# A change to a kernel

A Trainium2 kernel in raw Bass. Each change is traced through the code before it is run; then its result is given, and at the end why.

## The inputs

From the reference program:

~~~python
kernel_name = 'mk_seq_preln_d1_jaxref_r8_d914cf'
_drawn_inputs = setup_inputs
def setup_inputs(seed: int=0):
    np.random.seed(seed)
    _w = jnp.asarray
    def _L0_attn_setup():
        import jax, jax.numpy as jnp
        import numpy as np
        N_HEADS = 16
        HEAD_DIM = 64
        DIM = 128
        BATCH = 2
        SEQ = 256
        key = jax.random.key(seed)
        ks = jax.random.split(key, 6)
        hd = N_HEADS * HEAD_DIM
        scale_in = 1.0 / np.sqrt(DIM)
        scale_out = 1.0 / np.sqrt(hd)
        return {'x': jax.random.normal(ks[0], (BATCH, SEQ, DIM), dtype=jnp.float32), 'Wq': jax.random.normal(ks[1], (DIM, hd), dtype=jnp.float32) * scale_in, 'Wk': jax.random.normal(ks[2], (DIM, hd), dtype=jnp.float32) * scale_in, 'Wv': jax.random.normal(ks[3], (DIM, hd), dtype=jnp.float32) * scale_in, 'Wo': jax.random.normal(ks[4], (hd, DIM), dtype=jnp.float32) * scale_out, 'bo': jnp.zeros((DIM,), dtype=jnp.float32)}
    _L0_attn_in = _L0_attn_setup()
    def _L0_ffn_setup():
        import jax, jax.numpy as jnp
        import numpy as np
        NUM_EXPERTS = 160
        TOP_K = 8
        ROUTED_SCALE = 2.5
        HIDDEN = 128
        INTER = 64
        key = jax.random.key(seed)
        ks = jax.random.split(key, 7)
        B, S = (1, 256)
        return {'hidden_states': jax.random.normal(ks[0], (B, S, HIDDEN), dtype=jnp.float32), 'router_w': jax.random.normal(ks[1], (NUM_EXPERTS, HIDDEN), dtype=jnp.float32) * 0.02, 'expert_bias': jnp.zeros((NUM_EXPERTS,), dtype=jnp.float32), 'w_gate': jax.random.normal(ks[2], (NUM_EXPERTS, INTER, HIDDEN), dtype=jnp.float32) * 0.02, 'w_down': jax.random.normal(ks[3], (NUM_EXPERTS, HIDDEN, INTER), dtype=jnp.float32) * 0.02, 'w_gate_shared': jax.random.normal(ks[4], (INTER, HIDDEN), dtype=jnp.float32) * 0.02, 'w_down_shared': jax.random.normal(ks[5], (HIDDEN, INTER), dtype=jnp.float32) * 0.02}
    _L0_ffn_in = _L0_ffn_setup()
    _d = {'L0_attn_x': _L0_attn_in['x'], 'L0_attn_Wq': _L0_attn_in['Wq'], 'L0_attn_Wk': _L0_attn_in['Wk'], 'L0_attn_Wv': _L0_attn_in['Wv'], 'L0_attn_Wo': _L0_attn_in['Wo'], 'L0_attn_bo': _L0_attn_in['bo'], 'L0_ffn_router_w': _L0_ffn_in['router_w'], 'L0_ffn_expert_bias': _L0_ffn_in['expert_bias'], 'L0_ffn_w_gate': _L0_ffn_in['w_gate'], 'L0_ffn_w_down': _L0_ffn_in['w_down'], 'L0_ffn_w_gate_shared': _L0_ffn_in['w_gate_shared'], 'L0_ffn_w_down_shared': _L0_ffn_in['w_down_shared']}
    _x0 = _d['L0_attn_x']
    _d['L0_attn_x'] = jax.random.normal(jax.random.fold_in(jax.random.key(seed), 1), (16, 256, 128), dtype=_x0.dtype)
    del _x0
    return _d
def setup_inputs(seed=0):
    import zlib
    import numpy as np
    out = dict(_drawn_inputs(seed))
    spreads = {'L0_attn_bo': (0.0, 0.1), 'L0_ffn_expert_bias': (0.0, 0.578)}
    factors = {'L0_ffn_router_w': 3.685,
     'L0_ffn_w_gate': 3.522,
     'L0_ffn_w_down': 3.508,
     'L0_ffn_w_gate_shared': 3.117,
     'L0_ffn_w_down_shared': 3.07}
    for name, (base, spread) in spreads.items():
        noise = np.random.default_rng([zlib.crc32(name.encode()), seed]).standard_normal(out[name].shape)
        drawn = base * np.exp(spread * noise) if base else spread * noise
        out[name] = jnp.asarray(drawn.astype(out[name].dtype))
    for name, factor in factors.items():
        out[name] = (out[name] * factor).astype(out[name].dtype)
    return out
~~~

## The kernel

This version passes the check below. Parts that the changes do not touch are left out, as marked.

~~~python
import concourse.bass as bass
from concourse import mybir
from contextlib import ExitStack
F32 = mybir.dt.float32
F32R = mybir.dt.float32r
BF16 = mybir.dt.bfloat16
I32 = mybir.dt.int32
U32 = mybir.dt.uint32
ALU = mybir.AluOpType
ACT = mybir.ActivationFunctionType
AX = mybir.AxisListType
P = 128
B, SEQ, D = 16, 256, 128
H, DH = 16, 64
G = H // 2
T = B * SEQ
NT = T // P
TB = SEQ // P
E, INTER, TOPK = 160, 64, 8
ROUTED_SCALE = 2.5
EPS = 1e-5
NSTEP = B * G
NBLK = T * TOPK // P + E
GB = 4
RING = 4
YR = 4
E_EARLY = 90
SEQ_BLK = SEQ * TOPK // P
COMBINE_FROM = 14
NGRP = NBLK // GB
CLEAR = NBLK // 8
BC = -(-NBLK // P)
TURNS = NGRP // RING
# ... lines 34 to 36 left out
SCAT = [3, 4, 3, 3, 3]
SCAT_G = 6
assert sum(SCAT) == TB * TOPK
def build(nc, x, wqT, wkT, wv, wo, bo, rwT, ebias, wgd, wgsT, wdsT, out):
    slot_x = nc.dram_tensor("slot_x", [NBLK * P, D], F32).ap()
    block_y = nc.dram_tensor("block_y", [NBLK * P, D], F32).ap()
    with ExitStack() as ctx:
        def sb(name, shape, dt=F32, at=ctx):
            return at.enter_context(nc.sbuf_tensor(name, shape, dt))
        def sem(name):
            return ctx.enter_context(nc.semaphore(name))
        def wait(eng, s, value):
            if not isinstance(value, int) or value > 0:
                eng.wait_ge(s, value)
# ... lines 51 to 58 left out
        x_res = sb("x_res", [P, NT + TB, D])
# ... lines 60 to 69 left out
        with actx:
            def sa(name, shape, dt=F32):
                return sb(name, shape, dt, actx)
# ... lines 73 to 123 left out
            wsum = sa("wsum", [P, TB])
            wsc = sa("wsc", [P, TB])
            winv = sa("winv", [P, TB])
            m_hi = sa("m_hi", [D, H, D], F32R)
            m_lo = sa("m_lo", [D, H, D], F32R)
            wv_hi = sa("wv_hi", [D, H * DH], F32R)
            wv_lo = sa("wv_lo", [D, H * DH], F32R)
            wo_sb = sa("wo_sb", [P, G, D])
            bo_sb = sa("bo_sb", [P, TB, D])
            xn1 = sa("xn1", [P, TB, D])
            xnT_hi = sa("xnT_hi", [D, SEQ], F32R)
            xnT_lo = sa("xnT_lo", [D, SEQ], F32R)
            key_hi = sa("key_hi", [D, SEQ], F32R)
            key_lo = sa("key_lo", [D, SEQ], F32R)
            y_hi = sa("y_hi", [D, 2, 2, SEQ], F32R)
            y_lo = sa("y_lo", [D, 2, 2, SEQ], F32R)
            v_sb = sa("v_sb", [P, 2, TB, 2, P])
            p_sb = sa("p_sb", [P, 2, 2, TB, SEQ])
            pT_sb = sa("pT_sb", [P, 2, 2, TB, SEQ])
# ... lines 143 to 148 left out
            ve1 = sa("ve1", [P, TB])
            rs1 = sa("rs1", [P, TB])
            zero = sa("zero", [P, 8 * D])
            wqT_sb = sa("wqT_sb", [P, G, D])
            wkT_sb = sa("wkT_sb", [P, G, D])
            wv_sb = sa("wv_sb", [D, H * DH])
        yg = sb("yg", [P, YR, TOPK, D])
        blk_i = sb("blk_i", [P, NBLK], I32)
# ... lines 157 to 165 left out
        def bank(name, n=1, c=ctx):
            return c.enter_context(nc.psum_tensor(name, [P, n, 512], F32))
        psS = bank("psS", 2)
        psT = bank("psT", 2)
        psY = bank("psY")
        psVM = bank("psVM")
        psO = bank("psO")
        psA = bank("psA")
        consts = sem("consts")
        s = {}
        for name in """x0_in x_in wq_in wk_in wv_in c_in we_in zfill_a zfill_b yfill m_ps w_hi_ok w_lo_ok
                ln1_st ln1_ag ln1_ve ln1_rs ln1_xn xt_ps xt_hi xt_lo key_ok
                yq_ps yh_ok yl_ok v_ps v_ok s_ps nm_ok p_ok ri_ok pn_ok pna_ok t_ps pt0_ok pt1_ok o_ps ot_ok ao_ps
                xb_ok x1_ok ln2_st ln2_ag ln2_ve ln2_rs ln2_xn x2t_ps x2t_ok x2r_ok lg_ps z_ok ez_ok den_ok
                pr_ok top_ok rep_ok mask_ok rk_ps rk_cp sum_ok sm_ok s8_ok su_ok xs_ok eo_ok ti_ok eq_ok eqw_ok
# ... lines 181 to 190 left out
        def experts_of(eng, n):
            _, chosen = nc.values_load_multi_w_load_instructions(
                blk_i[0:1, bass.ds(n * GB, GB)], [eng.engine], min_val=0, max_val=E - 1,
                skip_runtime_bounds_check_because="the table holds min(expert, E - 1) of experts from 0")
            return chosen
        def live(b, g, lag, last=NSTEP):
            return not isinstance(b, int) or 0 <= G * b + g - lag < last
        def seq(b, lag):
            return not isinstance(b, int) or 0 <= b - lag < B
        def sequences(eng, body):
            body(0)
            body(1)
            body(2)
            body(3)
            with eng.Fori(4, B) as b:
                body(b)
            body(B)
            body(B + 1)
            body(B + 2)
        def heads(m, k):
            return m[:, k // 2 * 8 + k % 2:k // 2 * 8 + 8:2, :]
        def probs_transposed(eng, copy, h, g, u):
            wait(eng, s["t_ps"], 2 * u + h + 1)
            wait(eng, s["o_ps"], u - 1)
            copy(pT_sb[:, (g - 2) % 2, h].rearrange("p a t -> p (a t)"), psT[:, h, :]).then_inc(s[f"pt{h}_ok"], 1)
        block = ctx.enter_context(nc.Block())
        @block.sync
        def _(sp):
            xv = x.rearrange("b s d -> (b s) d").rearrange("(n p) d -> p n d", p=P)
            sp.dma_start(x_res[:, 0:TB, :], xv[:, 0:TB, :]).then_inc(s["x0_in"], 16)
            sp.dma_start(wqT_sb[:], wqT.rearrange("(g p) d -> p g d", p=P)).then_inc(s["wq_in"], 16)
            sp.dma_start(wkT_sb[:], wkT.rearrange("(g p) d -> p g d", p=P)).then_inc(s["wk_in"], 16)
            sp.dma_start(wv_sb[:], wv).then_inc(s["wv_in"], 16)
            sp.dma_start(x_res[:, TB:NT, :], xv[:, TB:NT, :]).then_inc(s["x_in"], 16)
            sp.dma_start(wo_sb[:], wo.rearrange("(g p) n -> p g n", p=P)).then_inc(s["c_in"], 16)
            sp.dma_start(rw_sb[:], rwT).then_inc(s["c_in"], 16)
            for i in range(TB):
                sp.dma_start(bo_sb[:, i, :], bo.partition_broadcast(P)).then_inc(s["c_in"], 16)
                sp.dma_start(eb_sb[:, i, :], ebias.partition_broadcast(P)).then_inc(s["c_in"], 16)
            sp.dma_start(wgs_sb[:], wgsT).then_inc(s["c_in"], 16)
            sp.dma_start(wds_sb[:], wdsT).then_inc(s["c_in"], 16)
            sp.wait_ge(consts, 5)
            def cleared(rows, c, n):
                v = rows.rearrange("(c p k) d -> p c (k d)", p=P, k=8)
                return v[:, bass.ds(c, n), :], zero[:, :].unsqueeze(1).broadcast_to([P, n, 8 * D])
            sp.dma_start(*cleared(slot_x, 0, CLEAR // 2)).then_inc(s["zfill_a"], 16)
            with sp.Fori(0, CLEAR // 4) as i:
                sp.wait_ge(s["s_ps"], 3 * i + 36)
                sp.dma_start(*cleared(slot_x, 2 * i + CLEAR // 2, 2)).then_inc(s["zfill_b"], 16)
            with sp.Fori(0, CLEAR // 2) as i:
                sp.wait_ge(s["s_ps"], 4 * i + 92)
                sp.dma_start(*cleared(block_y, 2 * i, 2)).then_inc(s["yfill"], 16)
            sp.wait_ge(s["w_lo_ok"], 5)
            sp.wait_ge(s["m_ps"], 1)
            sp.wait_ge(s["yfill"], 16 * (CLEAR // 2))
            with sp.Fori(0, (E - E_EARLY) // 10) as i:
                sp.wait_ge(s["s_ps"], 6 * i + 206)
                sp.dma_start(w_all[:, bass.ds(10 * i + E_EARLY, 10)], wgd[:, bass.ds(10 * i + E_EARLY, 10)]).then_inc(s["we_in"], 16)
            sp.wait_ge(s["ao_ps"], NSTEP)
            sp.wait_ge(s["x1_ok"], B)
            sp.wait_ge(s["xb_ok"], B)
            with sp.Fori(0, E_EARLY // 10) as i:
                sp.wait_ge(s["we_in"], 16 * i + 16 * ((E - E_EARLY) // 10))
                sp.dma_start(w_all[:, bass.ds(10 * i, 10)], wgd[:, bass.ds(10 * i, 10)]).then_inc(s["we_in"], 16)
            sp.wait_ge(s["wr_ok"], B)
            sp.wait_ge(s["be_ok"], B)
            sp.wait_ge(s["x2r_ok"], B)
            sp.wait_ge(s["scat"], 16 * NT * TOPK)
            xv = slot_x.rearrange("(n b p) d -> n p b d", b=GB, p=P)
            def load_group(it, r, first):
                n = RING * it + r
                if not first:
                    sp.wait_ge(s["xt2_ps"], n - RING + 1)
                sp.dma_start(xb[:, r], xv[bass.ds(n, 1)].rearrange("o p b d -> (o p) b d")).then_inc(ld[r], 16)
            ov = out.rearrange("b s d -> (b s) d").rearrange("(n p) d -> n p d", p=P)
            def store_out(n, r):
                sp.wait_ge(s["acc_ok"], n + 1)
                sp.dma_start(ov[bass.ds(n, 1)].rearrange("o p d -> (o p) d"), acc[:, r, :]).then_inc(sto[r], 16)
# ... lines 269 to 286 left out
            for r in range(YR):
                sp.wait_ge(sto[r], 16 * (NT // YR))
        @block.tensor
        def _(pe):
            def split_product(dst, wsl, xsl, last):
                for n, (a, c) in enumerate(((0, 0), (0, 1), (1, 0))):
                    m = pe.matmul(dst, wsl[a], xsl[c], start=(n == 0), stop=(n == 2))
                if last is not None:
                    m.then_inc(last, 1)
            def body(b):
                for g in range(G):
                    step = G * b + g
                    if live(b, g, 1):
                        u = step - 1
                        wait(pe, s["yh_ok"], u + 1)
                        wait(pe, s["yl_ok"], u + 1)
                        wait(pe, s["key_ok"], 2 * b if g == 0 else 2 * b + 2)
                        for h in range(2):
                            wait(pe, s["p_ok"], 4 * u - 2 + 2 * h)
                            for qt in range(TB):
                                q = (slice(None), (g - 1) % 2, h, slice(qt * P, (qt + 1) * P))
                                split_product(psS[:, h, qt * SEQ:(qt + 1) * SEQ], (y_hi[q], y_lo[q]), (key_hi[:], key_lo[:]),
                                              s["s_ps"] if qt == TB - 1 else None)
                    if live(b, g, 0):
                        if g == 0:
                            wait(pe, s["xt_hi"], b + 1)
                            wait(pe, s["xt_lo"], b + 1)
                        wait(pe, s["yl_ok"], step)
                        for h in range(2):
                            split_product(psY[:, 0, h * SEQ:(h + 1) * SEQ], (m_hi[:, 2 * g + h, :], m_lo[:, 2 * g + h, :]),
                                          (xnT_hi[:], xnT_lo[:]), s["yq_ps"] if h == 1 else None)
                    if g == G - 1 and live(b, g, 0):
                        values_read(b, g)
                        if seq(b, 1):
# ... lines 321 to 347 left out
                    if live(b, g, 4):
                        u = step - 4
                        wait(pe, s["ot_ok"], u + 1)
                        gp = (g - 4) % G
                        if gp == 0:
                            wait(pe, s["x1_ok"], b)
                        for i in range(TB):
                            m = pe.matmul(psA[:, 0, i * P:(i + 1) * P], oT_sb[:, (g - 4) % 2, i * P:(i + 1) * P],
                                          wo_sb[:, gp, :], start=(gp == 0 and i == 0), stop=(gp == G - 1),
                                          skip_group_check=True)
# ... lines 358 to 387 left out
            def values_read(b, g):
                if live(b, 0, 0):
                    wait(pe, s["v_ok"], G // 2 * b + g // 2 + 1)
# ... lines 391 to 402 left out
            def input_transpose(b):
                wait(pe, s["ln1_xn"], TB * (b + 1))
                for i in range(TB):
                    m = pe.transpose(psVM[:, 0, i * P:(i + 1) * P], xn1[:, i, :], ident[:])
                m.then_inc(s["xt_ps"], 1)
            pe.wait_ge(consts, 5)
            input_transpose(0)
            pe.wait_ge(s["wq_in"], 16)
            pe.wait_ge(s["wk_in"], 16)
            for g in range(G):
                for h in range(2):
                    r = slice(h * DH, (h + 1) * DH)
                    m = pe.matmul((psS, psT)[g // 4][:, h, g % 4 * D:(g % 4 + 1) * D], wqT_sb[r, g, :], wkT_sb[r, g, :],
                                  start=True, stop=True)
            m.then_inc(s["m_ps"], 1)
            pe.wait_ge(s["w_hi_ok"], 5)
            pe.wait_ge(s["w_lo_ok"], 5)
            pe.wait_ge(s["c_in"], 16 * (4 + 2 * TB))
            sequences(pe, body)
            pe.wait_ge(s["x2r_ok"], B)
            pe.wait_ge(s["ot_ok"], NSTEP)
# ... lines 424 to 426 left out
            def shared_hidden(n, r, first):
                if not first:
                    pe.wait_ge(s["hs_ok"], n - 1)
                pe.matmul((psO, psA)[r][0:INTER, 0, :], wgs_sb[:], xn2T_res[:, bass.ds(n * 4 * P, 4 * P)],
                          start=True, stop=True).then_inc(s["sh_ps"], 1)
            def shared_out(n, r, first):
                pe.wait_ge(s["hs_ok"], n + 1)
# ... lines 434 to 456 left out
            m.then_inc(s["b_ps"], 1)
            pe.wait_ge(s["shared_ok"], NT // 4)
            pe.wait_ge(s["tab_ok"], 1)
            pe.wait_ge(s["shared_ok"], NT // 4)
# ... lines 461 to 477 left out
            def downs(r, n):
                par = r % 2
                ps = ((psY, psVM), (psO, psA))[par]
                pe.wait_ge(s["h_ok"], n + 1)
                wait(pe, s["y_ok"], n - 1)
                for i in range(GB):
                    half = slice(i % 2 * INTER, (i % 2 + 1) * INTER)
                    m = pe.matmul(ps[i % 2][:, 0, i // 2 * P:(i // 2 + 1) * P], h_b[half, par, i // 2, :], w_b[half, r, i, INTER:],
                                  start=True, stop=True)
                m.then_inc(s["y_ps"], 1)
# ... lines 488 to 500 left out
            downs(RING - 1, NGRP - 1)
        @block.scalar
        def _(act):
            act.wait_ge(s["wv_in"], 16)
            act.copy(wv_hi[:], wv_sb[:]).then_inc(s["w_hi_ok"], 1)
            act.wait_ge(s["m_ps"], 1)
            for k in range(4):
                act.activation(heads(m_hi, k), (psS, psT)[k // 2][:, k % 2, :].rearrange("p (g d) -> p g d", g=4),
                               ACT.Copy, scale=DH ** -0.5).then_inc(s["w_hi_ok"], 1)
            def body(b):
                for g in range(G):
                    step = G * b + g
                    if live(b, g, 0):
                        wait(act, s["yq_ps"], step + 1)
                        wait(act, s["s_ps"], 2 * (step - 1))
                        act.copy(y_hi[:, g % 2].rearrange("p a t -> p (a t)"), psY[:, 0, :]).then_inc(s["yh_ok"], 1)
                    if g == 0 and live(b, g, 0):
                        wait(act, s["s_ps"], 2 * step)
                        wait(act, s["xt_hi"], b + 1)
                        wait(act, s["xt_lo"], b + 1)
                        act.copy(key_hi[:], xnT_hi[:].bitcast(F32)).then_inc(s["key_ok"], 1)
                        act.copy(key_lo[:], xnT_lo[:].bitcast(F32)).then_inc(s["key_ok"], 1)
                    if live(b, g, 1):
                        u = step - 1
                        wait(act, s["t_ps"], 2 * u - 2)
                        wait(act, s["ri_ok"], u - 1)
                        for h in range(2):
                            wait(act, s["nm_ok"], 2 * u + h + 1)
                            for qt in range(TB):
                                act.activation(p_sb[:, (g - 1) % 2, h, qt, :], psS[:, h, qt * SEQ:(qt + 1) * SEQ], ACT.Exp,
                                               bias=negmax[:, (g - 1) % 2, h, qt:qt + 1], scale=1.0,
                                               accum_out=rowsum[:, (g - 1) % 2, h, qt:qt + 1]).then_inc(s["p_ok"], 1)
                    if g % 2 == 0 and live(b, g, 0):
                        wait(act, s["v_ps"], G // 2 * b + g // 2 + 1)
                        wait(act, s["o_ps"], step - 2)
                        act.copy(v_sb[:, g // 2 % 2].rearrange("p t a d -> p (t a d)"), psVM[:, 0, :]).then_inc(s["v_ok"], 1)
                    if live(b, g, 2):
                        for h in range(2):
                            probs_transposed(act, act.copy, h, g, step - 2)
                    if live(b, g, 1):
                        u = step - 1
                        wait(act, s["ri_ok"], u + 1)
                        pq = p_sb[:, (g - 1) % 2, 1, 1, :]
                        act.activation(pq, pq, ACT.Copy, scale=rinv[:, (g - 1) % 2, 1, 1:2]).then_inc(s["pna_ok"], 1)
                    if g == 7 and seq(b, 1):
                        wait(act, s["z_ok"], b)
                        wait(act, s["den_ok"], b - 1)
                        act.activation(ez_sb[:], z_sb[:], ACT.Exp, scale=-1.0).then_inc(s["ez_ok"], 1)
                        wait(act, s["x2t_ok"], b)
                        act.copy(xn2T_res[:, bass.ds((b - 1) * SEQ, SEQ)], xn2T[:]).then_inc(s["x2r_ok"], 1)
            sequences(act, body)
            act.wait_ge(s["x2r_ok"], B)
            def shared(n, r, first):
                act.wait_ge(s["sh_ps"], n + 1)
                if not first:
                    act.wait_ge(s["sho_ps"], n - 1)
                act.activation(hs[:, r, :], (psO, psA)[r][0:INTER, 0, :], ACT.Silu).then_inc(s["hs_ok"], 1)
            for n in range(2):
                shared(n, n, True)
            with act.Fori(1, NT // 8) as it:
                for r in range(2):
                    shared(2 * it + r, r, False)
            act.wait_ge(s["sho_ps"], NT // 4)
            def evac(r, n):
                par = r % 2
                act.wait_ge(s["xt2_ps"], n + 1)
                wait(act, s["g_ps"], n - 1)
                act.copy(xbT[:, par].rearrange("p a t -> p (a t)"), psT[:, par, :]).then_inc(s["xt2_ok"], 1)
            def silu(r, n):
                par = r % 2
# ... lines 571 to 583 left out
            def store_y(r, n):
                par = r % 2
                act.wait_ge(s["y_ok"], n + 1)
                act.dma_start(block_y.rearrange("(n b p) d -> n p b d", b=GB, p=P)[bass.ds(n, 1)].rearrange("o p b d -> (o p) b d"),
                              y_b[:, par]).then_inc(sty[par], 16)
# ... lines 589 to 621 left out
            pool.tensor_tensor(rs1[:], ve1[:], half[:], ALU.pow).then_inc(s["ln1_rs"], 1)
# ... lines 623 to 632 left out
            def body(b):
                for g in range(G):
                    step = G * b + g
                    if g == 4 and seq(b, 2):
                        wait_apart(pool, s["mask_ok"], b - 1)
                        wait_apart(pool, s["scat"], 16 * TB * TOPK * (b - 2))
                        pool.tensor_scalar(xn2_src[:], xn2[:], 1.0, 1.0, ALU.mult, ALU.mult).then_inc(s["xs_ok"], 1)
                    if g == 4 and seq(b, 1):
                        wait(pool, s["ln2_ve"], b)
                        pool.tensor_tensor(rs2[:], ve2[:], half[:], ALU.pow).then_inc(s["ln2_rs"], 1)
                    if g == 5 and (not isinstance(b, int) or b < B):
                        wait(pool, s["ln1_ve"], b + 2)
                        pool.tensor_tensor(rs1[:], ve1[:], half[:], ALU.pow).then_inc(s["ln1_rs"], 1)
                    if live(b, g, 1):
                        u = step - 1
                        wait_apart(pool, s["ri_ok"], u + 1)
                        for k in range(3):
                            pq = p_sb[:, (g - 1) % 2, k // 2, k % 2, :]
                            pool.tensor_scalar(pq, pq, rinv[:, (g - 1) % 2, k // 2, k % 2:k % 2 + 1], 1.0, ALU.mult,
                                               ALU.mult).then_inc(s["pn_ok"], 1)
                    if g == 2 and live(b, g, 0):
                        if isinstance(b, int) and b == 0:
                            pool.wait_ge(s["c_in"], 16 * (4 + 2 * TB))
                        wait(pool, s["ln1_xn"], TB * (b + 1))
                        xr = x_res[:, bass.ds(b * TB, TB), :]
                        pool.tensor_tensor(xr, xr, bo_sb[:], ALU.add).then_inc(s["xb_ok"], 1)
                    scatter(b, g)
# ... lines 660 to 677 left out
            def slots_of(n, par):
                pool.tensor_copy(tok_idx[:, par], pos_u[:, bass.ds(n, YR), :]).then_inc(s["idx_cp"], 1)
# ... lines 680 to 705 left out
        def _(dve):
            def ln_stats(b, which, st, mv, ve):
                if which == "ln2":
                    wait_apart(dve, s["x1_ok"], b + 1)
                for i in range(TB):
                    src = x_res[:, bass.ds(b * TB + i, 1), :].rearrange("p o d -> p (o d)")
                    m = dve.bn_stats(st[:, i, :], src)
                m.then_inc(s[which + "_st"], 1)
                wait_apart(dve, s[which + "_st"], b + 1)
                for i in range(TB):
                    m = dve.bn_aggr(mv[:, i, :], st[:, i, :])
                m.then_inc(s[which + "_ag"], 1)
                wait(dve, s[which + "_ag"], b + 1)
                dve.tensor_scalar(ve[:], mv[:, :, 1], EPS, None, ALU.add).then_inc(s[which + "_ve"], 1)
            def ln_apply(b, which, dst, mv, rs):
                wait(dve, s[which + "_rs"], b + 1)
                for i in range(TB):
                    src = x_res[:, bass.ds(b * TB + i, 1), :].rearrange("p o d -> p (o d)")
                    dve.tensor_scalar(dst[:, i, :], src, mv[:, i, 0:1], rs[:, i:i + 1], ALU.subtract,
                                      ALU.mult).then_inc(s[which + "_xn"], 1)
            def input_split(b):
                wait(dve, s["xt_ps"], b + 1)
                wait(dve, s["v_ps"], G // 2 * b)
                wait(dve, s["yq_ps"], G * b)
                wait(dve, s["key_ok"], 2 * b)
                dve.tensor_copy(xnT_hi[:], psVM[:, 0, 0:SEQ]).then_inc(s["xt_hi"], 1)
                wait(dve, s["xt_hi"], b + 1)
                dve.tensor_tensor(xnT_lo[:], psVM[:, 0, 0:SEQ], xnT_hi[:].bitcast(F32), ALU.subtract).then_inc(s["xt_lo"], 1)
            held[dve] = dve.alloc_register("dve_wait")
            dve.wait_ge(s["x0_in"], 16)
            ln_stats(0, "ln1", st1, mv1, ve1)
            ln_apply(0, "ln1", xn1, mv1, rs1)
            input_split(0)
            dve.wait_ge(s["w_hi_ok"], 1)
            dve.tensor_tensor(wv_lo[:], wv_sb[:], wv_hi[:].bitcast(F32), ALU.subtract).then_inc(s["w_lo_ok"], 1)
            for k in range(4):
                dve.wait_ge(s["w_hi_ok"], k + 2)
                dve.scalar_tensor_tensor(out=heads(m_lo, k), in0=(psS, psT)[k // 2][:, k % 2, :].rearrange("p (g d) -> p g d", g=4),
                                         scalar=DH ** -0.5, in1=heads(m_hi, k).bitcast(F32), op0=ALU.mult,
                                         op1=ALU.subtract).then_inc(s["w_lo_ok"], 1)
            dve.wait_ge(s["x_in"], 16)
            dve.wait_ge(consts, 5)
            dve.wait_ge(s["b_pool"], 10)
            dve.tensor_copy(blk_num[:], blk_num_i[:]).then_inc(s["b_dve"], 1)
            dve.wait_ge(s["b_dve"], 1)
            dve.wait_ge(s["c_in"], 16 * (4 + 2 * TB))
            def choose(b, inverse_sums):
                n = b - 1
                wait(dve, s["ez_ok"], n)
                dve.tensor_scalar(score[:], ez_sb[:], -1.0, -1.0, ALU.mult, ALU.add).then_inc(s["den_ok"], 1)
                wait_apart(dve, s["den_ok"], n)
                for i in range(TB):
                    m = dve.max(top_s[:, i, :], score[:, i, :])
                m.then_inc(s["top_ok"], 1)
                inverse_sums()
                wait_apart(dve, s["top_ok"], n)
                for i in range(TB):
                    m = dve.match_replace(repl[:, i, :], top_s[:, i, :], score[:, i, :], 0.0)
                m.then_inc(s["rep_ok"], 1)
                wait(dve, s["rep_ok"], n)
                dve.tensor_tensor(mask[:], score[:], repl[:], ALU.not_equal).then_inc(s["mask_ok"], 1)
            def slots(b, inverse_sums):
# ... lines 768 to 773 left out
                wait(dve, s["rk_cp"], n)
                dve.tensor_scalar(cnt_i[:], rank_sb[:, TB, :], float(P - 1), None, ALU.add).then_inc(s["nbi_ok"], 1)
                wait(dve, s["st_ok"], 4 * (n - 1))
                dve.tensor_tensor(beyond[:], rank_sb[:, 0:TB, :], row(top_old), ALU.is_ge).then_inc(s["by_ok"], 1)
                wait(dve, s["nbi_ok"], n)
                dve.tensor_scalar(nb_i[:], cnt_i[:], P.bit_length() - 1, None, ALU.logical_shift_right).then_inc(s["nbs_ok"], 1)
                part_counts(n)
                wait(dve, s["nbs_ok"], n)
                dve.tensor_tensor(nb_new[:], nb_i[:], nb_old[:], ALU.subtract).then_inc(s["new_ok"], 1)
                wait(dve, s["new_ok"], n)
                dve.tensor_tensor_scan(taken[:], ones_row[:], nb_new[:], n_taken[:, 0:1], ALU.mult, ALU.add).then_inc(s["scan_ok"], 1)
            def row(t):
                return t[:].unsqueeze(1).broadcast_to([P, TB, E])
            def offsets(b, inverse_sums):
                n = b - 1
                wait(dve, s["scan_ok"], n)
                dve.tensor_tensor(first_new[:], taken[:], nb_new[:], ALU.subtract).then_inc(s["fn_ok"], 1)
                wait(dve, s["fn_ok"], n)
                dve.tensor_tensor(off_new[:], first_new[:], nb_old[:], ALU.subtract).then_inc(s["of_ok"], 1)
# ... lines 793 to 834 left out
            def part_counts(n):
                wait(dve, s["sum_ok"], n)
                dve.tensor_tensor(part_sum[:], mask_sum[:], mask[:, 0, :], ALU.add).then_inc(s["ws_ok"], 1)
                wait(dve, s["ws_ok"], n)
                dve.tensor_tensor(mask_sum[:], part_sum[:], mask[:, 1, :], ALU.add).then_inc(s["sum_ok"], 1)
# ... lines 840 to 853 left out
            def weights(b, inverse_sums):
# ... lines 855 to 866 left out
                wait(dve, s["eq_ok"], n)
                dve.tensor_tensor(eqw[:], eq[:], top_w[:].unsqueeze(2).broadcast_to(shape), ALU.mult).then_inc(s["eqw_ok"], 1)
                inverse_sums()
                wait(dve, s["wc_ok"], n)
                dve.tensor_scalar(wsc[:], wsum[:], -1e-9, 1.0 / ROUTED_SCALE, ALU.add, ALU.mult).then_inc(s["wi_ok"], 1)
                wait(dve, s["eqw_ok"], n)
                dve.tensor_reduce(w_e[:], eqw[:], AX.X, ALU.add).then_inc(s["we_ok"], 1)
# ... lines 874 to 877 left out
                dve.tensor_tensor(wE_res[:, bass.ds((b - 2) * TB, TB), :], w_e[:],
                                  winv[:].unsqueeze(2).broadcast_to([P, TB, TOPK]), ALU.mult).then_inc(s["wr_ok"], 1)
            def inverse_sums(b, g, step):
                if live(b, g, 1):
                    u = step - 1
                    wait(dve, s["p_ok"], 4 * u + 4)
                    wait(dve, s["pn_ok"], 3 * u - 3)
                    wait(dve, s["pna_ok"], u - 1)
                    dve.reciprocal(rinv[:, (g - 1) % 2], rowsum[:, (g - 1) % 2]).then_inc(s["ri_ok"], 1)
            def body(b):
                for g in range(G):
                    step = G * b + g
                    if live(b, g, 1):
                        u = step - 1
                        wait(dve, s["p_ok"], 4 * u - 4)
                        for h in range(2):
                            wait(dve, s["s_ps"], 2 * u + h + 1)
                            dve.tensor_reduce(negmax[:, (g - 1) % 2, h, :], psS[:, h, :].rearrange("p (i k) -> p i k", i=TB),
                                              AX.X, ALU.max, negate=True).then_inc(s["nm_ok"], 1)
                    if live(b, g, 0):
                        wait(dve, s["yh_ok"], step + 1)
                        wait(dve, s["s_ps"], 2 * (step - 1))
                        dve.tensor_tensor(y_lo[:, g % 2].rearrange("p a t -> p (a t)"), psY[:, 0, :],
                                          y_hi[:, g % 2].rearrange("p a t -> p (a t)").bitcast(F32), ALU.subtract).then_inc(s["yl_ok"], 1)
                    if g == 7 and live(b, g, 0):
                        input_split(b + 1)
                    if live(b, g, 3):
                        u = step - 3
                        wait(dve, s["o_ps"], u + 1)
                        wait(dve, s["ao_ps"], u - 1)
                        dve.tensor_copy(oT_sb[:, (g - 3) % 2, :], psO[:, 0, 0:SEQ]).then_inc(s["ot_ok"], 1)
                    if g == 7 or not seq(b, 2):
                        inverse_sums(b, g, step)
                    if seq(b, 2):
                        if g < 7:
                            (choose, slots, offsets, slot_numbers, new_state, chosen_slots, weights)[g](
                                b, lambda: inverse_sums(b, g, step))
                        else:
                            blocks(b)
                    if seq(b, 1):
                        if g == 3:
                            wait(dve, s["ao_ps"], G * b)
                            wait(dve, s["xb_ok"], b)
                            xr = x_res[:, bass.ds((b - 1) * TB, TB), :]
                            dve.tensor_tensor(xr, psA[:, 0, 0:SEQ].rearrange("p (i d) -> p i d", i=TB), xr, ALU.add).then_inc(s["x1_ok"], 1)
                            ln_stats(b - 1, "ln2", st2, mv2, ve2)
                        if g == 4:
                            wait(dve, s["x2t_ps"], b - 1)
                            wait(dve, s["xs_ok"], b - 1)
                            ln_apply(b - 1, "ln2", xn2, mv2, rs2)
                        if g == 5:
                            wait(dve, s["x2t_ps"], b)
                            wait(dve, s["lg_ps"], b - 1)
                            wait(dve, s["x2r_ok"], b - 1)
                            dve.tensor_copy(xn2T[:], psVM[:, 0, 0:SEQ]).then_inc(s["x2t_ok"], 1)
                        if g == 6:
                            wait(dve, s["lg_ps"], b)
                            wait(dve, s["ez_ok"], b - 1)
                            dve.tensor_tensor(z_sb[:], psVM[:, 0, 0:TB * E].rearrange("p (i e) -> p i e", i=TB), eb_sb[:], ALU.add).then_inc(s["z_ok"], 1)
                    if g == 4 and live(b, g, 0):
                        ln_stats(b + 1, "ln1", st1, mv1, ve1)
                    if g == 5 and live(b, g, 0):
                        wait(dve, s["xt_ps"], b + 1)
                        ln_apply(b + 1, "ln1", xn1, mv1, rs1)
            sequences(dve, body)
            def shared(n, r):
                dve.wait_ge(s["sho_ps"], n + 1)
                xr = x_res[:, bass.ds(4 * n, 4), :]
                dve.tensor_tensor(xr, psT[:, r, :].rearrange("p (i d) -> p i d", i=4), xr, ALU.add).then_inc(s["shared_ok"], 1)
            with dve.Fori(0, NT // 8) as it:
                for r in range(2):
                    shared(2 * it + r, r)
            dve.wait_ge(s["b_ps"], 1)
            dve.wait_ge(s["scat"], 16 * NT * TOPK)
            dve.tensor_scalar(blk_i[:], psY[:, 0, 0:NBLK], float(E - 1), None, ALU.min).then_inc(s["tab_ok"], 1)
            dve.wait_ge(s["tab_ok"], 1)
            dve.wait_ge(s["we_in"], 16 * ((E - E_EARLY) // 10 + E_EARLY // 10))
            def weights_of(r, n, first):
                if not first:
# ... lines 957 to 960 left out
            def combine(n, q, r):
                dve.wait_ge(gat[r], 16 * TOPK * (q + 1))
                w = wE_res[:, bass.ds(n, 1), :].rearrange("p o k -> p (o k)").unsqueeze(2).broadcast_to([P, TOPK, D])
                dve.tensor_tensor(yg[:, r], yg[:, r], w, ALU.mult).then_inc(s["yw_ok"], 1)
                dve.wait_ge(s["yw_ok"], n + 1)
                if not isinstance(q, int) or q > 0:
# ... lines 967 to 971 left out
            def turn(it):
                for r in range(RING):
                    weights_of(r, RING * it + r, False)
# ... lines 975 to 988 left out
_OUTS = [((B, SEQ, D), "float32")]
def kernel(**inputs):
# ... lines 991 to 993 left out
    from concourse.bass_utils import run_bass_kernel_spmd as _run
    pre = {k.replace("L0_attn_", "").replace("L0_ffn_", ""): _np.asarray(v) for k, v in inputs.items()}
    given = {
        "x": pre["x"], "WqT": pre["Wq"].T, "WkT": pre["Wk"].T, "Wv": pre["Wv"], "Wo": pre["Wo"], "bo": pre["bo"],
        "rwT": pre["router_w"].T, "ebias": pre["expert_bias"],
        "wgd": _np.concatenate([pre["w_gate"].transpose(2, 0, 1),
                                _np.tile(pre["w_down"].transpose(2, 0, 1), (2, 1, 1))], axis=2),
# ... lines 1001 to 1004 left out
    for name, a in given.items():
        a = _np.ascontiguousarray(a)
        arrays[f"in_{name}_dram"] = a
        args.append(nc.dram_tensor(f"in_{name}_dram", a.shape, _mybir.dt.from_np(a.dtype), kind="ExternalInput").ap())
    for i, (shape, dtype) in enumerate(_OUTS):
        dt = _mybir.dt.from_np(_np.dtype(dtype))
        args.append(nc.dram_tensor(f"out_{i}_dram", shape, dt, kind="ExternalOutput").ap())
# ... lines 1012 to 1015 left out
~~~

## The check

Each version is built for the chip and then run in the instruction-level simulator with its race detector on. The run must end, and the outputs must be finite and agree with the reference within bounds. A version can fail by a data race, a semaphore race, a deadlock, NaN or inf, wrong values, a read of memory that it has not written, or a refusal by the build. The simulator fills memory that was never written with NaN and refuses most reads of bytes that still belong to an earlier tile.

## Change 1, to the kernel above

~~~diff
--- before.py
+++ after.py
@@ -37,7 +37,7 @@
 SCAT = [3, 4, 3, 3, 3]
 SCAT_G = 6
 assert sum(SCAT) == TB * TOPK
-def build(nc, x, wqT, wkT, wv, wo, bo, rwT, ebias, wgd, wgsT, wdsT, out):
+def build(nc, x, wq, wk, wv, wo, bo, rwT, ebias, wgd, wgsT, wdsT, out):
     slot_x = nc.dram_tensor("slot_x", [NBLK * P, D], F32).ap()
     block_y = nc.dram_tensor("block_y", [NBLK * P, D], F32).ap()
     with ExitStack() as ctx:
@@ -124,8 +124,10 @@
             wsum = sa("wsum", [P, TB])
             wsc = sa("wsc", [P, TB])
             winv = sa("winv", [P, TB])
-            m_hi = sa("m_hi", [D, H, D], F32R)
-            m_lo = sa("m_lo", [D, H, D], F32R)
+            wq_hi = sa("wq_hi", [D, H * DH], F32R)
+            wq_lo = sa("wq_lo", [D, H * DH], F32R)
+            wk_hi = sa("wk_hi", [D, H * DH], F32R)
+            wk_lo = sa("wk_lo", [D, H * DH], F32R)
             wv_hi = sa("wv_hi", [D, H * DH], F32R)
             wv_lo = sa("wv_lo", [D, H * DH], F32R)
             wo_sb = sa("wo_sb", [P, G, D])
@@ -133,10 +135,8 @@
             xn1 = sa("xn1", [P, TB, D])
             xnT_hi = sa("xnT_hi", [D, SEQ], F32R)
             xnT_lo = sa("xnT_lo", [D, SEQ], F32R)
-            key_hi = sa("key_hi", [D, SEQ], F32R)
-            key_lo = sa("key_lo", [D, SEQ], F32R)
-            y_hi = sa("y_hi", [D, 2, 2, SEQ], F32R)
-            y_lo = sa("y_lo", [D, 2, 2, SEQ], F32R)
+            qk_hi = sa("qk_hi", [P, 2, 2, SEQ], F32R)
+            qk_lo = sa("qk_lo", [P, 2, 2, SEQ], F32R)
             v_sb = sa("v_sb", [P, 2, TB, 2, P])
             p_sb = sa("p_sb", [P, 2, 2, TB, SEQ])
             pT_sb = sa("pT_sb", [P, 2, 2, TB, SEQ])
@@ -149,8 +149,8 @@
             ve1 = sa("ve1", [P, TB])
             rs1 = sa("rs1", [P, TB])
             zero = sa("zero", [P, 8 * D])
-            wqT_sb = sa("wqT_sb", [P, G, D])
-            wkT_sb = sa("wkT_sb", [P, G, D])
+            wq_sb = sa("wq_sb", [D, H * DH])
+            wk_sb = sa("wk_sb", [D, H * DH])
             wv_sb = sa("wv_sb", [D, H * DH])
         yg = sb("yg", [P, YR, TOPK, D])
         blk_i = sb("blk_i", [P, NBLK], I32)
@@ -173,8 +173,8 @@
         psA = bank("psA")
         consts = sem("consts")
         s = {}
-        for name in """x0_in x_in wq_in wk_in wv_in c_in we_in zfill_a zfill_b yfill m_ps w_hi_ok w_lo_ok
-                ln1_st ln1_ag ln1_ve ln1_rs ln1_xn xt_ps xt_hi xt_lo key_ok
+        for name in """x0_in x_in wq_in wk_in wv_in c_in we_in zfill_a zfill_b yfill w_hi_ok w_lo_ok
+                ln1_st ln1_ag ln1_ve ln1_rs ln1_xn xt_ps xt_hi xt_lo
                 yq_ps yh_ok yl_ok v_ps v_ok s_ps nm_ok p_ok ri_ok pn_ok pna_ok t_ps pt0_ok pt1_ok o_ps ot_ok ao_ps
                 xb_ok x1_ok ln2_st ln2_ag ln2_ve ln2_rs ln2_xn x2t_ps x2t_ok x2r_ok lg_ps z_ok ez_ok den_ok
                 pr_ok top_ok rep_ok mask_ok rk_ps rk_cp sum_ok sm_ok s8_ok su_ok xs_ok eo_ok ti_ok eq_ok eqw_ok
@@ -218,10 +218,9 @@
         def _(sp):
             xv = x.rearrange("b s d -> (b s) d").rearrange("(n p) d -> p n d", p=P)
             sp.dma_start(x_res[:, 0:TB, :], xv[:, 0:TB, :]).then_inc(s["x0_in"], 16)
-            sp.dma_start(wqT_sb[:], wqT.rearrange("(g p) d -> p g d", p=P)).then_inc(s["wq_in"], 16)
-            sp.dma_start(wkT_sb[:], wkT.rearrange("(g p) d -> p g d", p=P)).then_inc(s["wk_in"], 16)
+            sp.dma_start(wq_sb[:], wq).then_inc(s["wq_in"], 16)
+            sp.dma_start(wk_sb[:], wk).then_inc(s["wk_in"], 16)
             sp.dma_start(wv_sb[:], wv).then_inc(s["wv_in"], 16)
-            sp.dma_start(x_res[:, TB:NT, :], xv[:, TB:NT, :]).then_inc(s["x_in"], 16)
             sp.dma_start(wo_sb[:], wo.rearrange("(g p) n -> p g n", p=P)).then_inc(s["c_in"], 16)
             sp.dma_start(rw_sb[:], rwT).then_inc(s["c_in"], 16)
             for i in range(TB):
@@ -229,6 +228,7 @@
                 sp.dma_start(eb_sb[:, i, :], ebias.partition_broadcast(P)).then_inc(s["c_in"], 16)
             sp.dma_start(wgs_sb[:], wgsT).then_inc(s["c_in"], 16)
             sp.dma_start(wds_sb[:], wdsT).then_inc(s["c_in"], 16)
+            sp.dma_start(x_res[:, TB:NT, :], xv[:, TB:NT, :]).then_inc(s["x_in"], 16)
             sp.wait_ge(consts, 5)
             def cleared(rows, c, n):
                 v = rows.rearrange("(c p k) d -> p c (k d)", p=P, k=8)
@@ -240,8 +240,7 @@
             with sp.Fori(0, CLEAR // 2) as i:
                 sp.wait_ge(s["s_ps"], 4 * i + 92)
                 sp.dma_start(*cleared(block_y, 2 * i, 2)).then_inc(s["yfill"], 16)
-            sp.wait_ge(s["w_lo_ok"], 5)
-            sp.wait_ge(s["m_ps"], 1)
+            sp.wait_ge(s["w_lo_ok"], 3)
             sp.wait_ge(s["yfill"], 16 * (CLEAR // 2))
             with sp.Fori(0, (E - E_EARLY) // 10) as i:
                 sp.wait_ge(s["s_ps"], 6 * i + 206)
@@ -293,6 +292,14 @@
                     m = pe.matmul(dst, wsl[a], xsl[c], start=(n == 0), stop=(n == 2))
                 if last is not None:
                     m.then_inc(last, 1)
+            def scores(par, qt):
+                q = (par, 0, slice(qt * P, (qt + 1) * P))
+                for n, (a, c) in enumerate(((qk_hi, qk_hi), (qk_hi, qk_lo), (qk_lo, qk_hi))):
+                    for h in range(2):
+                        r = slice(h * DH, (h + 1) * DH)
+                        m = pe.matmul(psS[:, h, qt * SEQ:(qt + 1) * SEQ], a[(r, *q)], c[r, par, 1, :],
+                                      start=(n == 0), stop=(n == 2))
+                m.then_inc(s["s_ps"], 1)
             def body(b):
                 for g in range(G):
                     step = G * b + g
@@ -300,21 +307,18 @@
                         u = step - 1
                         wait(pe, s["yh_ok"], u + 1)
                         wait(pe, s["yl_ok"], u + 1)
-                        wait(pe, s["key_ok"], 2 * b if g == 0 else 2 * b + 2)
-                        for h in range(2):
-                            wait(pe, s["p_ok"], 4 * u - 2 + 2 * h)
-                            for qt in range(TB):
-                                q = (slice(None), (g - 1) % 2, h, slice(qt * P, (qt + 1) * P))
-                                split_product(psS[:, h, qt * SEQ:(qt + 1) * SEQ], (y_hi[q], y_lo[q]), (key_hi[:], key_lo[:]),
-                                              s["s_ps"] if qt == TB - 1 else None)
+                        for qt in range(TB):
+                            wait(pe, s["p_ok"], 4 * u - 2 + 2 * qt)
+                            scores((g - 1) % 2, qt)
                     if live(b, g, 0):
                         if g == 0:
                             wait(pe, s["xt_hi"], b + 1)
                             wait(pe, s["xt_lo"], b + 1)
                         wait(pe, s["yl_ok"], step)
-                        for h in range(2):
-                            split_product(psY[:, 0, h * SEQ:(h + 1) * SEQ], (m_hi[:, 2 * g + h, :], m_lo[:, 2 * g + h, :]),
-                                          (xnT_hi[:], xnT_lo[:]), s["yq_ps"] if h == 1 else None)
+                        cols = slice(g * P, (g + 1) * P)
+                        for i, (hi, lo) in enumerate(((wq_hi, wq_lo), (wk_hi, wk_lo))):
+                            split_product(psY[:, 0, i * SEQ:(i + 1) * SEQ], (hi[:, cols], lo[:, cols]),
+                                          (xnT_hi[:], xnT_lo[:]), s["yq_ps"] if i == 1 else None)
                     if g == G - 1 and live(b, g, 0):
                         values_read(b, g)
                         if seq(b, 1):
@@ -351,6 +355,8 @@
                         gp = (g - 4) % G
                         if gp == 0:
                             wait(pe, s["x1_ok"], b)
+                        if isinstance(b, int) and step == 4:
+                            pe.wait_ge(s["c_in"], 16 * (4 + 2 * TB))
                         for i in range(TB):
                             m = pe.matmul(psA[:, 0, i * P:(i + 1) * P], oT_sb[:, (g - 4) % 2, i * P:(i + 1) * P],
                                           wo_sb[:, gp, :], start=(gp == 0 and i == 0), stop=(gp == G - 1),
@@ -407,17 +413,8 @@
                 m.then_inc(s["xt_ps"], 1)
             pe.wait_ge(consts, 5)
             input_transpose(0)
-            pe.wait_ge(s["wq_in"], 16)
-            pe.wait_ge(s["wk_in"], 16)
-            for g in range(G):
-                for h in range(2):
-                    r = slice(h * DH, (h + 1) * DH)
-                    m = pe.matmul((psS, psT)[g // 4][:, h, g % 4 * D:(g % 4 + 1) * D], wqT_sb[r, g, :], wkT_sb[r, g, :],
-                                  start=True, stop=True)
-            m.then_inc(s["m_ps"], 1)
-            pe.wait_ge(s["w_hi_ok"], 5)
-            pe.wait_ge(s["w_lo_ok"], 5)
-            pe.wait_ge(s["c_in"], 16 * (4 + 2 * TB))
+            pe.wait_ge(s["w_hi_ok"], 3)
+            pe.wait_ge(s["w_lo_ok"], 3)
             sequences(pe, body)
             pe.wait_ge(s["x2r_ok"], B)
             pe.wait_ge(s["ot_ok"], NSTEP)
@@ -501,32 +498,26 @@
             downs(RING - 1, NGRP - 1)
         @block.scalar
         def _(act):
+            act.wait_ge(s["wq_in"], 16)
+            act.activation(wq_hi[:], wq_sb[:], ACT.Copy, scale=DH ** -0.5).then_inc(s["w_hi_ok"], 1)
+            act.wait_ge(s["wk_in"], 16)
+            act.copy(wk_hi[:], wk_sb[:]).then_inc(s["w_hi_ok"], 1)
             act.wait_ge(s["wv_in"], 16)
             act.copy(wv_hi[:], wv_sb[:]).then_inc(s["w_hi_ok"], 1)
-            act.wait_ge(s["m_ps"], 1)
-            for k in range(4):
-                act.activation(heads(m_hi, k), (psS, psT)[k // 2][:, k % 2, :].rearrange("p (g d) -> p g d", g=4),
-                               ACT.Copy, scale=DH ** -0.5).then_inc(s["w_hi_ok"], 1)
             def body(b):
                 for g in range(G):
                     step = G * b + g
                     if live(b, g, 0):
                         wait(act, s["yq_ps"], step + 1)
                         wait(act, s["s_ps"], 2 * (step - 1))
-                        act.copy(y_hi[:, g % 2].rearrange("p a t -> p (a t)"), psY[:, 0, :]).then_inc(s["yh_ok"], 1)
-                    if g == 0 and live(b, g, 0):
-                        wait(act, s["s_ps"], 2 * step)
-                        wait(act, s["xt_hi"], b + 1)
-                        wait(act, s["xt_lo"], b + 1)
-                        act.copy(key_hi[:], xnT_hi[:].bitcast(F32)).then_inc(s["key_ok"], 1)
-                        act.copy(key_lo[:], xnT_lo[:].bitcast(F32)).then_inc(s["key_ok"], 1)
+                        act.copy(qk_hi[:, g % 2].rearrange("p a t -> p (a t)"), psY[:, 0, :]).then_inc(s["yh_ok"], 1)
                     if live(b, g, 1):
                         u = step - 1
                         wait(act, s["t_ps"], 2 * u - 2)
                         wait(act, s["ri_ok"], u - 1)
-                        for h in range(2):
-                            wait(act, s["nm_ok"], 2 * u + h + 1)
-                            for qt in range(TB):
+                        for qt in range(TB):
+                            wait(act, s["nm_ok"], 2 * u + qt + 1)
+                            for h in range(2):
                                 act.activation(p_sb[:, (g - 1) % 2, h, qt, :], psS[:, h, qt * SEQ:(qt + 1) * SEQ], ACT.Exp,
                                                bias=negmax[:, (g - 1) % 2, h, qt:qt + 1], scale=1.0,
                                                accum_out=rowsum[:, (g - 1) % 2, h, qt:qt + 1]).then_inc(s["p_ok"], 1)
@@ -727,7 +718,6 @@
                 wait(dve, s["xt_ps"], b + 1)
                 wait(dve, s["v_ps"], G // 2 * b)
                 wait(dve, s["yq_ps"], G * b)
-                wait(dve, s["key_ok"], 2 * b)
                 dve.tensor_copy(xnT_hi[:], psVM[:, 0, 0:SEQ]).then_inc(s["xt_hi"], 1)
                 wait(dve, s["xt_hi"], b + 1)
                 dve.tensor_tensor(xnT_lo[:], psVM[:, 0, 0:SEQ], xnT_hi[:].bitcast(F32), ALU.subtract).then_inc(s["xt_lo"], 1)
@@ -737,18 +727,16 @@
             ln_apply(0, "ln1", xn1, mv1, rs1)
             input_split(0)
             dve.wait_ge(s["w_hi_ok"], 1)
+            dve.scalar_tensor_tensor(out=wq_lo[:], in0=wq_sb[:], scalar=DH ** -0.5, in1=wq_hi[:].bitcast(F32), op0=ALU.mult,
+                                     op1=ALU.subtract).then_inc(s["w_lo_ok"], 1)
+            dve.wait_ge(s["w_hi_ok"], 2)
+            dve.tensor_tensor(wk_lo[:], wk_sb[:], wk_hi[:].bitcast(F32), ALU.subtract).then_inc(s["w_lo_ok"], 1)
+            dve.wait_ge(s["w_hi_ok"], 3)
             dve.tensor_tensor(wv_lo[:], wv_sb[:], wv_hi[:].bitcast(F32), ALU.subtract).then_inc(s["w_lo_ok"], 1)
-            for k in range(4):
-                dve.wait_ge(s["w_hi_ok"], k + 2)
-                dve.scalar_tensor_tensor(out=heads(m_lo, k), in0=(psS, psT)[k // 2][:, k % 2, :].rearrange("p (g d) -> p g d", g=4),
-                                         scalar=DH ** -0.5, in1=heads(m_hi, k).bitcast(F32), op0=ALU.mult,
-                                         op1=ALU.subtract).then_inc(s["w_lo_ok"], 1)
-            dve.wait_ge(s["x_in"], 16)
             dve.wait_ge(consts, 5)
             dve.wait_ge(s["b_pool"], 10)
             dve.tensor_copy(blk_num[:], blk_num_i[:]).then_inc(s["b_dve"], 1)
             dve.wait_ge(s["b_dve"], 1)
-            dve.wait_ge(s["c_in"], 16 * (4 + 2 * TB))
             def choose(b, inverse_sums):
                 n = b - 1
                 wait(dve, s["ez_ok"], n)
@@ -890,15 +878,15 @@
                     if live(b, g, 1):
                         u = step - 1
                         wait(dve, s["p_ok"], 4 * u - 4)
-                        for h in range(2):
-                            wait(dve, s["s_ps"], 2 * u + h + 1)
-                            dve.tensor_reduce(negmax[:, (g - 1) % 2, h, :], psS[:, h, :].rearrange("p (i k) -> p i k", i=TB),
+                        for qt in range(TB):
+                            wait(dve, s["s_ps"], 2 * u + qt + 1)
+                            dve.tensor_reduce(negmax[:, (g - 1) % 2, :, qt], psS[:, :, qt * SEQ:(qt + 1) * SEQ],
                                               AX.X, ALU.max, negate=True).then_inc(s["nm_ok"], 1)
                     if live(b, g, 0):
                         wait(dve, s["yh_ok"], step + 1)
                         wait(dve, s["s_ps"], 2 * (step - 1))
-                        dve.tensor_tensor(y_lo[:, g % 2].rearrange("p a t -> p (a t)"), psY[:, 0, :],
-                                          y_hi[:, g % 2].rearrange("p a t -> p (a t)").bitcast(F32), ALU.subtract).then_inc(s["yl_ok"], 1)
+                        dve.tensor_tensor(qk_lo[:, g % 2].rearrange("p a t -> p (a t)"), psY[:, 0, :],
+                                          qk_hi[:, g % 2].rearrange("p a t -> p (a t)").bitcast(F32), ALU.subtract).then_inc(s["yl_ok"], 1)
                     if g == 7 and live(b, g, 0):
                         input_split(b + 1)
                     if live(b, g, 3):
@@ -931,10 +919,14 @@
                             wait(dve, s["x2r_ok"], b - 1)
                             dve.tensor_copy(xn2T[:], psVM[:, 0, 0:SEQ]).then_inc(s["x2t_ok"], 1)
                         if g == 6:
+                            if isinstance(b, int) and b == 1:
+                                dve.wait_ge(s["c_in"], 16 * (4 + 2 * TB))
                             wait(dve, s["lg_ps"], b)
                             wait(dve, s["ez_ok"], b - 1)
                             dve.tensor_tensor(z_sb[:], psVM[:, 0, 0:TB * E].rearrange("p (i e) -> p i e", i=TB), eb_sb[:], ALU.add).then_inc(s["z_ok"], 1)
                     if g == 4 and live(b, g, 0):
+                        if isinstance(b, int) and b == 0:
+                            dve.wait_ge(s["x_in"], 16)
                         ln_stats(b + 1, "ln1", st1, mv1, ve1)
                     if g == 5 and live(b, g, 0):
                         wait(dve, s["xt_ps"], b + 1)
@@ -994,7 +986,7 @@
     from concourse.bass_utils import run_bass_kernel_spmd as _run
     pre = {k.replace("L0_attn_", "").replace("L0_ffn_", ""): _np.asarray(v) for k, v in inputs.items()}
     given = {
-        "x": pre["x"], "WqT": pre["Wq"].T, "WkT": pre["Wk"].T, "Wv": pre["Wv"], "Wo": pre["Wo"], "bo": pre["bo"],
+        "x": pre["x"], "Wq": pre["Wq"], "Wk": pre["Wk"], "Wv": pre["Wv"], "Wo": pre["Wo"], "bo": pre["bo"],
         "rwT": pre["router_w"].T, "ebias": pre["expert_bias"],
         "wgd": _np.concatenate([pre["w_gate"].transpose(2, 0, 1),
                                 _np.tile(pre["w_down"].transpose(2, 0, 1), (2, 1, 1))], axis=2),
~~~

### Trace

1. Inventory of the diff, in order.
   - `build` signature: `wq, wk` replace `wqT, wkT`.
   - SBUF: `m_hi/m_lo` become `wq_hi/lo` and `wk_hi/lo`. `key_*` and `y_*` become `qk_hi/lo`. `wqT_sb/wkT_sb` become `wq_sb/wk_sb`.
   - Semaphores `m_ps` and `key_ok` are removed.
   - SP: new weight loads, the `x_in` load moves behind the `c_in` loads, and `w_lo_ok` is awaited at 3.
   - PE: new `scores` (psS banks 0 and 1), `p_ok` waits by `qt`, projections into psY, `c_in` wait at step 4, and startup products removed.
   - ACT: three weight copies, `qk_hi` copy, key copies removed, and exp loop order is `qt` then `h`.
   - DVE: `key_ok` wait removed, three low parts, waits moved, reduce per `qt` over both banks, and `qk_lo`.
   - Host: untransposed Wq and Wk.

2. Is the new layout safe under the later `w_all` loads? The two M tensors took 2·16·128·4 = 16384 B, and the four weight parts take 4·1024·4 = 16384 B. `y_*` and `qk_*` are equal at 4096 B each. The two key tensors free 2048 B, so later `actx` buffers move down and space does not grow. SP overwrites staging only after `sp.wait_ge(s["w_lo_ok"], 3)`. DVE makes three increments, the last after reading `wv_sb`, and each follows the matching `w_hi_ok`, so the ACT reads are finished too. PE never reads the staging tensors. The `w_all` allocation is left out.

3. Who writes the new weights? ACT waits `wq_in` 16, writes `wq_hi` scaled by 1/8, and increments. It then does `wk_hi` and `wv_hi`. DVE waits 1, 2 and 3 and writes wq/8 - hi, wk - hi and wv - hi. PE waits for 3 on both semaphores. These are SBUF operands in the same start quadrant. No write is missing.

4. Projection at g=0: columns 0:128 of Wq give a [128,256] result in psY columns 0:256, and Wk fills 256:512. Partitions 0:64 are head 0 and 64:128 head 1. The second group's start clears bank bits, but the first group is already complete. ACT waits `yq_ps` step+1, and DVE waits `yh_ok` step+1, which orders the two reads of psY. PE's next write waits `yl_ok` step. psY stays ordered by bank.

5. Is `qk_hi` overwritten early? At step 2, ACT waits `s_ps` 2, meaning both `qt` of u=0 are complete, and rewrites slot 0. At step 64 it waits 126, meaning u=62 is complete. At step 127 the value is 252, covering u=125, with the same slot parity. DVE has the same wait. With the key copies gone, `xnT_*` is read by projections and probably by the hidden values block. `input_split` keeps `yq_ps` and `v_ps`, so dropping `key_ok` removes no needed order among printed readers.

6. Moved input waits. `wo_sb` is first used in the `live(b, g, 4)` block at step 4, directly after the new `c_in` wait of 128. The increments are 4+2·2 = 8 DMAs, or 128, which matches. `eb_sb` is read at b=1, g=6, after its wait. `x_res` beyond TB is first read by `ln_stats(1)` at b=0, g=4, after `x_in`. Pool adds `bo` for b=1 only after `ln1_xn` 4, which follows that. Pool's own `c_in` wait at b=0, g=2 remains. These moves hold.

7. Values and shapes in `scores`: `a[(r, par, 0, qt slice)]` is [64,128] and `c[r, par, 1, :]` is [64,256]. The output is [128,256] in bank h. The terms are hi·hi, hi·lo and lo·hi. h=0 and h=1 use row tiles 0:64 and 64:128 but write separate banks, so the row-tile rule on the PSUM page is respected. Interleaved groups have one open group per bank. The qt=1 start clears bits over the whole bank, after the qt=0 group has ended. Arithmetic is sound.

8. Does any count deadlock? At u=0 the `p_ok` values are -2 and 0, both skipped. At u=1 they are 2 and 4, reached by exps of u=0. At u=127 they are 506 and 508, and u=126 brings the total to 508. `nm_ok` reaches 2u+2 and `s_ps` 2u+2. The cycle is open: scores, reduce, exp, next scores.

9. Which bank does each engine hold during one step? The old loop completed both `qt` of bank h before incrementing `s_ps`, so DVE read bank 0 while PE wrote bank 1. The new first `scores` call writes columns 0:256 of banks 0 and 1 and increments `s_ps` to 1. DVE then runs `tensor_reduce(..., psS[:, :, 0:256])`, reading banks 0 and 1. PE's next wait is `wait(pe, s["p_ok"], 4 * u - 2 + 2 * qt)`, which is 0 at u=0 and is skipped. PE therefore starts `scores(0, 1)` into columns 256:512 of the same banks, over all partitions. Neither side waits for the other.

10. Does a later value close that overlap? At u=1, qt=1 asks `p_ok` 4, meaning exps of u=0. DVE's reduce of u=1, qt=0 has only `s_ps` 3 and `p_ok` 0 in front of it. At u=64 PE asks 256, again the previous step's total. The overlap recurs on every step.

11. Other pairs on psS. ACT's exp of qt=0 waits `nm_ok` 2u+1, while DVE's reduce of qt=1 needs only `s_ps` 2u+2: two readers on the same banks. PE's qt=0 product of u needs `p_ok` 4u-2, so ACT may still be reading columns 256:512 of u-1. Bytes are disjoint in each pair, so no stale value follows, but the Trainium skill's PSUM page states that different engines collide on one bank and 32-partition quadrant even at disjoint columns, and asks for guards by bank rather than by address.

12. Remaining: `negmax[:, par, :, qt]` is [P,2], matching a reduce of [P,2,256] along X. Exp writes the same four rowsum entries before the reciprocal at `p_ok` 4u+4. No further fault appears here.

13. Weighing: startup, layout, counts and arithmetic trace through. The one finding is psS, where the split moved from per bank to per column half across both banks. PE write against DVE read is unordered from u=0 onward. If the check judged only bytes, the version would pass; since a PSUM bank conflict counts as a data race, the forecast is a race on psS at the first scores.

Verdict before the run: it fails with a data race (chance of passing: 42 in 100).

### Result

The version failed with a data race.

~~~text
PsumBankConflict: PSUM bank conflict (core 0): DVE READ(psS) and the earlier PE WRITE(psS) both use PSUM bank 0, partitions 0-31, and nothing orders them: the earlier instruction is PE instruction #25 and engine DVE is only synchronized with PE instructions through #20.
Prior Instruction I-529 :  PE Matmult out=[dt.float32@psS_set+256:[[1024, 128], [1, 256]]] in=[dt.float32r@qk_hi_set+256:[[1024, 64], [1, 256]], dt.float32r@qk_lo_set+128:[[1024, 64], [1, 128]]] start_tensor_calc=False stop_tensor_calc=True tile_size=(64, 128) tile_position=(0, 0) 
Current Instruction I-5455 : DVE TensorReduce wait:S[s_ps]>=1 out=[dt.float32@negmax_set:[[8, 128], [2, 2]]] in=[dt.float32@psS_set:[[1024, 128], [512, 2], [1, 256]]] op=AluOpType.max axis=AxisListType.X negate=True  update:S[nm_ok]++1
~~~

## Trying a fix

Steps 9 to 11 found it: I-5455 on DVE reads psS bank 0 after s_ps 1, while I-529, PE #25, writes +256; DVE is ordered only through #20. The repair hands over whole banks, which also separates the ACT pairs, and keeps the interleaved row tiles.

~~~diff
--- before.py
+++ after.py
@@ -293,12 +293,14 @@
                 if last is not None:
                     m.then_inc(last, 1)
-            def scores(par, qt):
-                q = (par, 0, slice(qt * P, (qt + 1) * P))
-                for n, (a, c) in enumerate(((qk_hi, qk_hi), (qk_hi, qk_lo), (qk_lo, qk_hi))):
-                    for h in range(2):
-                        r = slice(h * DH, (h + 1) * DH)
-                        m = pe.matmul(psS[:, h, qt * SEQ:(qt + 1) * SEQ], a[(r, *q)], c[r, par, 1, :],
-                                      start=(n == 0), stop=(n == 2))
-                m.then_inc(s["s_ps"], 1)
+            def scores(par):
+                for qt in range(TB):
+                    q = (par, 0, slice(qt * P, (qt + 1) * P))
+                    for n, (a, c) in enumerate(((qk_hi, qk_hi), (qk_hi, qk_lo), (qk_lo, qk_hi))):
+                        for h in range(2):
+                            r = slice(h * DH, (h + 1) * DH)
+                            m = pe.matmul(psS[:, h, qt * SEQ:(qt + 1) * SEQ], a[(r, *q)], c[r, par, 1, :],
+                                          start=(n == 0), stop=(n == 2))
+                            if qt == TB - 1 and n == 2:
+                                m.then_inc(s["s_ps"], 1)
             def body(b):
                 for g in range(G):
@@ -308,7 +310,6 @@
                         wait(pe, s["yh_ok"], u + 1)
                         wait(pe, s["yl_ok"], u + 1)
-                        for qt in range(TB):
-                            wait(pe, s["p_ok"], 4 * u - 2 + 2 * qt)
-                            scores((g - 1) % 2, qt)
+                        wait(pe, s["p_ok"], 4 * u)
+                        scores((g - 1) % 2)
                     if live(b, g, 0):
                         if g == 0:
@@ -516,7 +517,7 @@
                         wait(act, s["t_ps"], 2 * u - 2)
                         wait(act, s["ri_ok"], u - 1)
-                        for qt in range(TB):
-                            wait(act, s["nm_ok"], 2 * u + qt + 1)
-                            for h in range(2):
+                        for h in range(2):
+                            wait(act, s["nm_ok"], 2 * u + h + 1)
+                            for qt in range(TB):
                                 act.activation(p_sb[:, (g - 1) % 2, h, qt, :], psS[:, h, qt * SEQ:(qt + 1) * SEQ], ACT.Exp,
                                                bias=negmax[:, (g - 1) % 2, h, qt:qt + 1], scale=1.0,
@@ -879,7 +880,7 @@
                         u = step - 1
                         wait(dve, s["p_ok"], 4 * u - 4)
-                        for qt in range(TB):
-                            wait(dve, s["s_ps"], 2 * u + qt + 1)
-                            dve.tensor_reduce(negmax[:, (g - 1) % 2, :, qt], psS[:, :, qt * SEQ:(qt + 1) * SEQ],
+                        for h in range(2):
+                            wait(dve, s["s_ps"], 2 * u + h + 1)
+                            dve.tensor_reduce(negmax[:, (g - 1) % 2, h, :], psS[:, h, :].rearrange("p (i k) -> p i k", i=TB),
                                               AX.X, ALU.max, negate=True).then_inc(s["nm_ok"], 1)
                     if live(b, g, 0):
~~~

Each `s_ps` increment now follows the last write to its bank, DVE and ACT read one bank per count, and `p_ok` 4u holds PE until every exp of u-1 has read psS. `s_ps`, `nm_ok` and `p_ok` keep their totals, and PE waited for 4u before its last scores already, so no cycle forms. The risk is a hidden fault in the moved input waits or in a left-out reader; the printed ones trace clean. Chance of passing: 86 in 100.

The patched version passed the check.

The run confirms that handing over whole banks removes the conflict and that the counts close; the patched version was not run on a chip. It cures the fault. Given up are the reduce of one column half beside the products of the next, and the start at `p_ok` 4u-2, which the kernel before the change made safely, on bank 0 alone. Scores with `h` outermost could keep that early start but would lose the interleaved row tiles. The ACT hunk was not tested alone.

## Why change 1 failed

The rule is from the PSUM page of the Trainium skill: no two engines may use one bank × 32-partition quadrant together, even at disjoint columns.

Before the change, each bank was complete before its `s_ps` increment, and PE waited for the exps of a bank before rewriting it.

A chip could be harmed too, whenever the two accesses overlap in time: the page reports PSUM_COLLISION and mostly wrong data for colliding readers. This kernel on a chip: not run.

The trace in hindsight. The forecast was right. Step 9 decided it, and the message names the pair that it predicted.

The recounts hold: 128 for `c_in`, `p_ok` 506 and 508 at u=127, 256 at u=64, `s_ps` 126 and 252, and 16384 B on each side.

Step 11's further pairs, ACT against DVE and PE against ACT, follow from the waits but were not reported. The patched version has neither.

Step 5 guessed at the hidden values readers, and step 2 left the `w_all` allocation open. The patched version's pass gives both support in the simulator, not on a chip.

To carry over. When a PSUM handshake is re-split from per bank to per column range, recheck every engine pair by bank × quadrant: a semaphore raised after one column half does not protect a reader while the next half is written into the same bank.
